# A change to a kernel

A Trainium2 kernel in Tile. Each change is traced through the code before it is run; then its result is given, and at the end why.

## The inputs

The reference program's inputs, by name, type and shape:

~~~text
L0_attn_x: float32 [2, 2048, 256]
L0_attn_W_kv: float32 [256, 64]
L0_attn_g_kv: float32 [64]
L0_attn_W_kdec: float32 [64, 256]
L0_attn_W_vdec: float32 [64, 256]
L0_attn_W_q: float32 [256, 128]
L0_attn_W_qdec: float32 [128, 256]
L0_attn_W_krope: float32 [256, 512]
L0_attn_W_qrope: float32 [128, 512]
L0_attn_W_o: float32 [256, 256]
L0_ffn_w_gate: int32 [768, 256]
L0_ffn_w_up: int32 [768, 256]
L0_ffn_w_down: int32 [256, 768]
~~~

## The kernel

This version passes the check below. Parts that the changes do not touch are left out, as marked.

~~~python
import math
from contextlib import ExitStack
import concourse.bass as bass
import concourse.tile as tile
from concourse import mybir
from concourse.masks import make_identity
from concourse._compat import with_exitstack
FP = mybir.dt.float32
FR = mybir.dt.float32r
I32 = mybir.dt.int32
AF = mybir.ActivationFunctionType
ALU = mybir.AluOpType
AX = mybir.AxisListType
PSUM = bass.MemoryType.PSUM
DRAM = bass.MemoryType.DRAM
P = 128
B, T, C = 2, 2048, 256
NH, HD, RD = 16, 16, 32
KVR, QR = 64, 128
HID = 768
CH = 512
NC = T // CH
# ... lines 23 to 95 stand in the diff
    nc = tc.nc
    const = ctx.enter_context(tc.tile_pool(name="const", bufs=1))
# ... lines 98 to 114 stand in the diff
        return t
    def inverse_sqrt(dst, src, eps):
        nc.gpsimd.tensor_scalar_add(dst, src, eps)
        nc.gpsimd.tensor_tensor(dst, dst, neg_half, ALU.pow)
    def layernorm(dst, src, name):
        stats = small.tile([P, NT, 6], FP, tag="stats", name=f"stats_{name}")
        mv = small.tile([P, NT, 2], FP, tag="mv", name=f"mv_{name}")
        rstd = small.tile([P, NT], FP, tag="rstd", name=f"rstd_{name}")
        for t in range(NT):
            nc.vector.bn_stats(out=stats[:, t, :], in_=src[:, t, :])
            nc.vector.bn_aggr(out=mv[:, t, :], in_=stats[:, t, :])
        inverse_sqrt(rstd, mv[:, :, 1], LN_EPS)
        for t in range(NT):
            nc.vector.tensor_scalar(dst[:, t, :], src[:, t, :], mv[:, t, 0:1], rstd[:, t:t + 1],
                                    ALU.subtract, ALU.mult)
    def transposed(dst, tp, src):
        for d in range(2):
            for t in range(NT):
                nc.tensor.transpose(tp[:, d, t * P:(t + 1) * P], src[:, t, d * P:(d + 1) * P], ident)
        nc.scalar.copy(dst, tp)
    kd, qd = {}, {}
    for b in range(B):
        for g in range(NC):
# ... lines 138 to 155 stand in the diff
        rope = actx.enter_context(tc.tile_pool(name="rope", bufs=3))
# ... lines 157 to 163 stand in the diff
            return w
        def staged(src, shape, name):
            w = rope.tile(shape, FP, tag="tcos" if shape[0] == P else "done", bufs=3 if shape[0] == P else 2, name=name)
            nc.sync.dma_start(out=w, in_=src)
            return w
        w_kv_sb = weight(w_kv, [P, 2, KVR], "w_kv_sb", True)
        w_q_sb = weight(w_q, [P, 2, QR], "w_q_sb", True)
        g_sb = weight(g_kv, [KVR, 1], "g_sb")
        w_kr_raw = [staged(w_kr[d * P:(d + 1) * P, :], [P, NH * 64], f"w_kr_raw_{d}") for d in range(2)]
        cos_sb = acst.tile([P, T], FP, tag="cos", name="cos_sb")
        sin_sb = acst.tile([P, T], FP, tag="sin", name="sin_sb")
# ... lines 175 to 182 stand in the diff
            of = raw.rearrange("p (e h s r) -> p s e h r", e=2, h=8, s=4)
            for s in range(2):
                nc.scalar.copy(to[:, s], of[:, s])
        def content_columns(w, raw):
            nc.gpsimd.tensor_copy(w.rearrange("p (h c) -> p h c", h=NH),
                                  raw.rearrange("p (h c) -> p h c", h=NH)[:, :, RD + 1:RD + 1 + HD])
        w_qr_sb = acst.tile([P, NH * RD], FP, tag="w_qr", name="w_qr_sb")
        w_qc_sb = acst.tile([P, NH * HD], FP, tag="w_qc", name="w_qc_sb")
        w_kc_sb = acst.tile([KVR, NH * HD], FP, tag="w_kc", name="w_kc_sb")
        w_kr_sb = acst.tile([P, 2, NH * RD], FP, tag="w_kr", name="w_kr_sb")
        for d in range(2):
            rope_columns(w_kr_sb[:, d, :], w_kr_raw[d])
        rope_columns(w_qr_sb, w_qh_raw)
        content_columns(w_qc_sb, w_qh_raw)
        content_columns(w_kc_sb, w_kc_raw)
        ones = acst.tile([NH, CH], FP, tag="ones", name="ones")
        nc.vector.memset(ones, 1.0)
        xln, qc, kvc, xns, kvns = {}, {}, {}, {}, {}
# ... lines 201 to 208 stand in the diff
                xln[b, g] = xT = prep.tile([P, 2, CH], FP, tag="xln", name=f"xln_{n}")
                transposed(xT, two(f"tp_{n}"), xns[b, g])
            def compressed():
                xT = xln[b, g]
                ps = two(f"kvq_{n}")
                kv = ps[:, 0, :NT * KVR].rearrange("p (t r) -> p t r", t=NT)
                for t in range(NT):
# ... lines 216 to 221 stand in the diff
                nc.vector.tensor_reduce(ms, sq, AX.X, ALU.add)
# ... lines 223 to 233 stand in the diff
                    nc.tensor.transpose(ktp[:, t * P:(t + 1) * P], kvns[b, g][:, t, :], ident)
                kvc[b, g] = prep.tile([KVR, CH], FP, tag="kvc", name=f"kvc_{n}")
                nc.vector.tensor_scalar(kvc[b, g], ktp, g_sb, None, ALU.mult)
            return norm, turn, compressed, kv_turn
        def project_jobs(b, g):
            n = f"{b}_{g}"
            def rope_job(e, k):
                def job():
                    name = f"{'qk'[k]}_{n}_{e}"
                    ps = two(f"rp_{name}")
                    for s in range(2):
                        cols = slice((2 * e + s) * P, (2 * e + s + 1) * P)
                        if k:
                            for d in range(2):
                                nc.tensor.matmul(ps[:, s, :], lhsT=w_kr_sb[:, d, cols], rhs=xln[b, g][:, d, :],
                                                 start=(d == 0), stop=(d == 1))
                        else:
                            nc.tensor.matmul(ps[:, s, :], lhsT=w_qr_sb[:, cols], rhs=qc[b, g],
                                             start=True, stop=True)
                    cols = slice(g * CH, (g + 1) * CH)
                    tcos = rope.tile([P, 2, CH], FP, tag="tcos", bufs=3, name=f"tcos_{name}")
                    tsin = rope.tile([P, 2, CH], FP, tag="tsin", bufs=2, name=f"tsin_{name}")
                    for t, table in ((tcos, cos_sb), (tsin, sin_sb)):
                        nc.vector.tensor_tensor(t, ps, table[:, cols].unsqueeze(1).to_broadcast([P, 2, CH]),
                                                ALU.mult)
                    nc.gpsimd.tensor_tensor(tcos[:, 0, :], tcos[:, 0, :], tsin[:, 1, :], ALU.subtract)
                    nc.gpsimd.tensor_tensor(tcos[:, 1, :], tcos[:, 1, :], tsin[:, 0, :], ALU.add)
                    for s in range(2):
                        row = HD + s * (RD // 2)
                        nc.sync.dma_start(out=(qd, kd)[k][b, g][8 * e:8 * e + 8, row:row + RD // 2, :],
                                          in_=tcos[:, s, :])
                return job
            def content_job(k):
                def job():
                    ps = two(f"cp_{'qk'[k]}_{n}")
                    for e in range(2):
                        nc.tensor.matmul(ps[:, e, :], lhsT=(w_qc_sb, w_kc_sb)[k][:, e * P:(e + 1) * P],
                                         rhs=(qc, kvc)[k][b, g], start=True, stop=True)
                    done = rope.tile([P, 2, CH], FP, tag="done", bufs=2, name=f"cont_{'qk'[k]}_{n}")
                    nc.scalar.copy(done, ps)
                    for e in range(2):
                        nc.sync.dma_start(out=(qd, kd)[k][b, g][8 * e:8 * e + 8, :HD, :], in_=done[:, e, :])
                    if k:
                        nc.sync.dma_start(out=kd[b, g][:, DIM, :], in_=ones)
                return job
            def v_job():
                v_ps = two(f"v_{n}").rearrange("p a f -> p (a f)")
# ... lines 281 to 290 stand in the diff
        with tc.manual_schedule(engines={mybir.EngineType.PE}):
            for job in chains[0]:
                job()
# ... lines 294 to 299 stand in the diff
                    chain[k]()
                ropes[3]()
                rest[0]()
                if i + 2 < len(chunks):
                    chains[i + 2][0]()
# ... lines 305 to 461 stand in the diff
    nc.tensor.transpose(ltp[:1, :P], largest, ident)
# ... lines 463 to 469 stand in the diff
    x1, x2 = {}, {}
    x1d = {one: dram.tile([P, NT * C], FP, tag="x1d_%d_%d" % one, name="x1d_%d_%d" % one) for one in groups}
    aT = {}
    def turned(b, g):
# ... lines 474 to 480 stand in the diff
        for t in range(NT):
            for d in range(2):
                nc.tensor.matmul(ps[:, t * C:(t + 1) * C], lhsT=aT[b, g][:, d, t * P:(t + 1) * P],
                                 rhs=w_o_sb[:, d, :], start=(d == 0), stop=(d == 1))
        xf = x1[b, g].rearrange("p t d -> p (t d)")
        nc.vector.tensor_tensor(xf, ps, xf, ALU.add)
        nc.sync.dma_start(out=x1d[b, g], in_=xf)
    def split(name, shape, **kw):
        return [fp.tile(shape, FR, tag=f"{name[:2]}_{s}", name=f"{name}_{s}", **kw) for s in ("hi", "lo")]
    def normalized(b, g):
        n = f"f_{b}_{g}"
        xn = fp.tile([P, NT, C], FP, tag="xn", name=f"xn_{n}")
        layernorm(xn, x1[b, g], n)
        tp = big(f"tp_{n}")
        x2[b, g] = hi, lo = split(f"x2_{n}", [P, 2, CH])
        for d in range(2):
            for t in range(NT):
                nc.tensor.transpose(tp[:, d, t * P:(t + 1) * P], xn[:, t, d * P:(d + 1) * P], ident)
        nc.scalar.copy(hi, tp)
        nc.vector.tensor_tensor(lo, tp, hi.bitcast(FP), ALU.subtract)
    parts = {}
    def hidden(b, g, f):
# ... lines 503 to 512 stand in the diff
        h = fp.tile([P, CH], FP, tag="h", name=f"h_{n}")
        nc.vector.scalar_tensor_tensor(h, ps[:, 1, :], WS, s, ALU.mult, ALU.mult)
        nc.scalar.copy(parts[b, g][0][:, f, :], h)
        nc.gpsimd.tensor_tensor(parts[b, g][1][:, f, :], h, parts[b, g][0][:, f, :].bitcast(FP), ALU.subtract)
    def finished(b, g):
        n = f"{b}_{g}"
        ps = big(f"d_{n}").rearrange("p a f -> p (a f)")
        for t in range(NT):
# ... lines 521 to 527 stand in the diff
        nc.sync.dma_start(out=out[b, g * CH:(g + 1) * CH, :].rearrange("(t p) d -> p t d", p=P), in_=y)
    with tc.manual_schedule(engines={mybir.EngineType.PE}):
        turned(*groups[0])
        turned(*groups[1])
        projected(*groups[0])
        projected(*groups[1])
        normalized(*groups[0])
        for i, one in enumerate(groups):
            parts[one] = split("hT_%d_%d" % one, [P, NF, CH])
            for f in range(NF):
                hidden(*one, f)
                if f == 0 and i + 2 < len(groups):
                    turned(*groups[i + 2])
                if f == 1 and i:
                    finished(*groups[i - 1])
                if f == 1 and i + 2 < len(groups):
                    projected(*groups[i + 2])
                if f == 2 and i + 1 < len(groups):
# ... lines 546 to 551 stand in the diff
            gp = gctx.enter_context(tc.tile_pool(name="gp", bufs=1))
            def full(src, shape, name):
                raw = gp.tile(shape, I32, tag="raw", name=f"{name}_raw")
                nc.sync.dma_start(out=raw, in_=src.rearrange("(c p) f -> p c f", p=P))
                w = gp.tile(shape, FP, tag=name, name=name)
                nc.vector.tensor_scalar(w, raw, WS, None, ALU.mult)
                return w
            f_g = full(w_gate_t, [P, 2, HID], "f_g")
            f_u = full(w_up_t, [P, 2, HID], "f_u")
            f_d = full(w_down_t, [P, NF, C], "f_d")
            for b, g in groups:
                n = f"g_{b}_{g}"
                xs = gp.tile([P, NT, C], FP, tag="xs", name=f"xs_{n}")
                nc.sync.dma_start(out=xs.rearrange("p t d -> p (t d)"), in_=x1d[b, g])
                xn = gp.tile([P, NT, C], FP, tag="xn", name=f"xn_{n}")
                layernorm(xn, xs, n)
                xT = gp.tile([P, 2, CH], FP, tag="xT", name=f"xT_{n}")
                transposed(xT, big(f"tp_{n}"), xn)
                hT = gp.tile([P, NF, CH], FP, tag="hT", name=f"hT_{n}")
                for f in range(NF):
                    ps = big(f"gu_{n}_{f}")
                    for k, w in enumerate((f_g, f_u)):
                        for d in range(2):
                            nc.tensor.matmul(ps[:, k, :], lhsT=w[:, d, f * P:(f + 1) * P], rhs=xT[:, d, :],
                                             start=(d == 0), stop=(d == 1))
                    s = gp.tile([P, CH], FP, tag="s", name=f"silu_{n}_{f}")
                    nc.scalar.activation(s, ps[:, 0, :], AF.Silu)
                    nc.vector.tensor_tensor(hT[:, f, :], ps[:, 1, :], s, ALU.mult)
                ps = big(f"d_{n}").rearrange("p a f -> p (a f)")
# ... lines 581 to 588 left out
_OUT = (B, T, C)
def kernel(**inputs):
# ... lines 591 to 594 left out
    def by_head(pairs):
        rows = pairs[0][1].shape[0]
        w = np.zeros((rows, NH, 64), np.float32)
        for first, a in pairs:
# ... lines 599 to 622 left out
    for name, a in arrays.items():
        a = np.ascontiguousarray(a)
        fed[f"in_{name}_dram"] = a
        args.append(nc.dram_tensor(f"in_{name}_dram", a.shape, mybir.dt.from_np(a.dtype), kind="ExternalInput").ap())
    args.append(nc.dram_tensor("out_0_dram", _OUT, FP, kind="ExternalOutput").ap())
# ... lines 628 to 631 left out
~~~

## The check

Each version is built for the chip and then run in the instruction-level simulator with its race detector on. The run must end, and the outputs must be finite and agree with the reference within bounds. A version can fail by a data race, a semaphore race, a deadlock, NaN or inf, wrong values, a read of memory that it has not written, or a refusal by the build. The simulator fills memory that was never written with NaN and refuses most reads of bytes that still belong to an earlier tile. Tile gives a tile its slot at its first write; tiles of one tag take their slots in the order in which the code first writes them, while other ready work may be reordered; a deadlock over slots is found when the kernel is built.

## Change 1, to the kernel above

~~~diff
--- before.py
+++ after.py
@@ -23,73 +23,90 @@
 NT = CH // P
 NU = 4
 VW = HD + 1
+VT = NH * VW + 15
 DIM = HD + RD
 ROWS = DIM + 1
-AHEAD = 3
+QS = 256
+NH2 = T // QS
+EARLY, LAG = 3, 4
+KEPT = (0, 1, 2, 3, 4, 5, 5, 6)
 LN_EPS = 1e-5
 RMS_EPS = 1e-6
 NEG = -3.0e38
 WS = 1.0 / 127.0
 SCALE = 1.0 / math.sqrt(DIM)
-def woven(lead, follow, ahead, slack):
-    due, at = [], 0.0
-    for _, groups, _ in follow:
-        due.append(at)
-        at += sum(sum(c for _, c in jobs) + cost for jobs, _, cost in groups)
-    queue, total, done = [], [], 0.0
-    for i, (jobs, last) in enumerate(lead):
-        queue += [(i, job, c, None) for job, c in jobs]
-        queue[-1] = (*queue[-1][:3], last)
-        done += sum(c for _, c in jobs)
-        total.append(done)
-    place, done, at, owed, count = 0, 0.0, 0.0, 0.0, 0
-    waiting, closing = [], None
+def woven(lead, follow, hooks, early, lag, ahead, slack):
+    slots, first, ends = [], [], {}
+    for i, groups in enumerate(follow):
+        first.append(max(len(slots) - early, 0))
+        for jobs, close, last in groups:
+            slots += [(i, *job) for job in jobs]
+            ends[len(slots) - 1] = close, last
+    cost = [0.0]
+    for slot in slots:
+        cost.append(cost[-1] + slot[3])
+    queue, total = [], []
+    for i, (jobs, chain) in enumerate(lead):
+        queue += [(i, job, c, chain if n == len(jobs) - 1 else None) for n, (job, c) in enumerate(jobs)]
+        total.append((total[-1] if total else 0.0) + sum(c for _, c in jobs))
+    place, done, owed, count = 0, 0.0, 0.0, 0
+    chains, lasts, closing = [], [], []
     def lead_job():
         nonlocal place, done, count
-        i, job, c, last = queue[place]
+        i, job, c, chain = queue[place]
         job()
         place, done, count = place + 1, done + c, count + 1
-        if last:
-            waiting.append((i, count, last))
+        if chain:
+            chains.append([i, count, list(chain)])
+        run(False)
         return c
-    def flush(least):
-        for one in [w for w in waiting if w[1] + least <= count]:
-            waiting.remove(one)
-            one[2]()
+    def run(now, through=-1):
+        for one in list(chains):
+            while one[2]:
+                job, least, most, tensor = one[2][0]
+                waited = count - one[1]
+                if one[0] > through and waited < (least if now or not tensor else most):
+                    break
+                job()
+                one[1] = count
+                del one[2][0]
+            if not one[2]:
+                chains.remove(one)
     def close():
-        nonlocal closing, at
-        flush(4)
-        job, cost, last = closing
+        run(True)
+        job, last = closing.pop(0)[1]
         job()
-        at += cost
-        if last:
-            waiting.append((-1, count, last))
-        closing = None
-    for i, (first, groups, last) in enumerate(follow):
+        for one in lasts:
+            one()
+        lasts[:] = [last] if last else []
+    for k in range(len(slots) + lag):
+        for hook in hooks.get(k, []):
+            hook()
+        i = slots[min(k + early, len(slots) - 1)][0]
         while place < len(queue) and queue[place][0] <= i:
             lead_job()
             owed = 0.0
-        if any(w[0] == i for w in waiting):
-            flush(0)
-        first()
-        for n, (jobs, job, cost) in enumerate(groups):
-            for k, (one, c) in enumerate(jobs):
-                one()
-                count += 1
-                at += c
-                if closing and k == 1:
-                    close()
-                rate = 0.0
-                for m in range(i + 1, min(i + 1 + ahead, len(follow))):
-                    left = max(due[m] - slack - at, 1.0)
-                    rate = max(rate, (total[m] - done) / left)
-                owed += rate * c
-                while place < len(queue) and queue[place][0] <= i + ahead and owed > 0:
-                    owed -= lead_job()
-                flush(6)
-            closing = (job, cost, last if n == len(groups) - 1 else None)
-    close()
-    flush(0)
+        run(False, i)
+        for m in range(k + early if k else 0, k + early + 1):
+            if m < len(slots) and slots[m][1]:
+                slots[m][1]()
+        if k < len(slots):
+            slots[k][2]()
+            count += 1
+            if k in ends:
+                closing.append((k, ends[k]))
+            rate = 0.0
+            for m in range(i + 1, min(i + 1 + ahead, len(follow))):
+                left = max(cost[first[m]] - slack - cost[k + 1], 1.0)
+                rate = max(rate, (total[m] - done) / left)
+            owed += rate * slots[k][3]
+            while place < len(queue) and queue[place][0] <= i + ahead and owed > 0:
+                owed -= lead_job()
+        run(False)
+        if closing and k - closing[0][0] >= lag:
+            close()
+    for one in lasts:
+        one()
 @with_exitstack
 def block_kernel(ctx: ExitStack, tc: tile.TileContext, x, w_kv, g_kv, w_kc, w_v, w_q, w_qh, w_kr, w_o,
                  w_gate_t, w_up_t, w_down_t, cos_t, sin_t, out):
@@ -98,17 +115,15 @@
     dram = ctx.enter_context(tc.tile_pool(name="dram", bufs=1, space=DRAM))
     small = ctx.enter_context(tc.tile_pool(name="small", bufs=3))
     qkv = ExitStack()
-    vpool = qkv.enter_context(tc.tile_pool(name="vpool", side="right", bufs=B * NC))
+    vpool = qkv.enter_context(tc.tile_pool(name="vpool", side="right", bufs=NC + 1))
+    fpool = qkv.enter_context(tc.tile_pool(name="fpool", side="right", bufs=1))
     kpool = qkv.enter_context(tc.tile_pool(name="kpool", side="right", bufs=2 * NC))
-    qpool = qkv.enter_context(tc.tile_pool(name="qpool", side="right", bufs=AHEAD + 3))
+    qpool = qkv.enter_context(tc.tile_pool(name="qpool", side="right", bufs=7))
     ident = const.tile([P, P], FP, tag="ident", name="ident")
     make_identity(nc, ident)
     neg_half = const.tile([P, NT], FP, tag="neg_half", name="neg_half")
     nc.gpsimd.memset(neg_half, -0.5)
-    mask = const.tile([P, CH], FP, tag="mask", name="mask")
-    nc.gpsimd.memset(mask, 0.0)
-    nc.gpsimd.affine_select(out=mask[:, CH - P:], in_=mask[:, CH - P:], compare_op=ALU.is_ge, fill=NEG,
-                            base=0, pattern=[[-1, P]], channel_multiplier=1)
+    w_o_sb = const.tile([P, 2, C], FP, tag="w_o", name="w_o_sb")
     def load_x(pool, b, g, **kw):
         t = pool.tile([P, NT, C], FP, tag="x", name=f"x_{b}_{g}", **kw)
         nc.sync.dma_start(out=t, in_=x[b, g * CH:(g + 1) * CH, :].rearrange("(t p) d -> p t d", p=P))
@@ -138,18 +153,24 @@
             kd[b, g] = dram.tile([NH, ROWS, CH], FP, tag=f"kd_{b}_{g}", name=f"kd_{b}_{g}")
             qd[b, g] = dram.tile([NH, DIM, CH], FP, tag=f"qd_{b}_{g}", name=f"qd_{b}_{g}")
     vv = {}
-    steps = [(b, u, g) for b in range(B) for u in range(NU) for g in range(NC)]
+    vd = {one: dram.tile([P, NT, VT], FP, tag="vd_%d_%d" % one, name="vd_%d_%d" % one) for one in kd}
+    ad = {one: dram.tile([CH, C], FP, tag="ad_%d_%d" % one, name="ad_%d_%d" % one) for one in kd}
+    steps = [(b, u, h) for b in range(B) for u in range(NU) for h in range(NH2)]
     kT, qT = {}, {}
     def load_k(b, u, g):
         kT[b, u, g] = t = kpool.tile([P, 2, CH], FP, tag="kT", name=f"kT_{b}_{u}_{g}")
         for a in range(2):
             src = kd[b, g][4 * u:4 * u + 4].rearrange("(p a) r f -> a r p f", a=2)
             nc.sync.dma_start(out=t[64 * a:64 * a + ROWS], in_=src[a])
-    def load_q(b, u, g):
-        qT[b, u, g] = t = qpool.tile([P, 2, CH], FP, tag="qT", name=f"qT_{b}_{u}_{g}")
+    def load_q(b, u, h):
+        qT[b, u, h] = t = qpool.tile([P, 2, QS], FP, tag="qT", name=f"qT_{b}_{u}_{h}")
+        g, half = divmod(h, 2)
         for a in range(2):
-            src = qd[b, g][4 * u:4 * u + 4].rearrange("(p a) r f -> a r p f", a=2)
+            src = qd[b, g][4 * u:4 * u + 4, :, half * QS:(half + 1) * QS].rearrange("(p a) r f -> a r p f", a=2)
             nc.sync.dma_start(out=t[64 * a:64 * a + DIM], in_=src[a])
+    def load_v(b, g):
+        vv[b, g] = t = vpool.tile([P, NT, VT], FP, tag="v", name=f"v_{b}_{g}")
+        nc.sync.dma_start(out=t, in_=vd[b, g])
     with ExitStack() as actx:
         acst = actx.enter_context(tc.tile_pool(name="acst", bufs=1))
         prep = actx.enter_context(tc.tile_pool(name="prep", bufs=2))
@@ -157,7 +178,7 @@
         ps_two = actx.enter_context(tc.tile_pool(name="ps_two", bufs=4, space=PSUM))
         def two(name):
             return ps_two.tile([P, 2, CH], FP, tag="two", name=name)
-        xt = {(0, 0): load_x(prep, 0, 0)}
+        xt = {(0, 0): load_x(prep, 0, 0, bufs=3)}
         def weight(src, shape, name, split=None):
             w = acst.tile(shape, FP, tag=name, name=name)
             nc.sync.dma_start(out=w, in_=src.rearrange("(c p) f -> p c f", p=P) if split else src)
@@ -175,8 +196,9 @@
         for dst, src in ((cos_sb, cos_t[:RD // 2, :]), (sin_sb, sin_t[RD // 2:, :])):
             nc.sync.dma_start(out=dst, in_=src.unsqueeze(0).to_broadcast([8, RD // 2, T]))
         w_qh_raw = staged(w_qh, [P, NH * 64], "w_qh_raw")
-        xt[0, 1] = load_x(prep, 0, 1)
+        xt[0, 1] = load_x(prep, 0, 1, bufs=3)
         w_v_sb = weight(w_v, [KVR, NH * HD], "w_v_sb")
+        nc.sync.dma_start(out=w_o_sb, in_=w_o.rearrange("(c p) f -> p c f", p=P))
         w_kc_raw = staged(w_kc, [KVR, NH * 64], "w_kc_raw")
         def rope_columns(w, raw):
             to = w.rearrange("p (e s h r) -> p s e h r", e=2, s=2, h=8)
@@ -201,8 +223,6 @@
         def chain_jobs(b, g):
             n = f"{b}_{g}"
             def norm():
-                if (b, g) not in xt:
-                    xt[b, g] = load_x(prep, b, g)
                 xns[b, g] = xn = prep.tile([P, NT, C], FP, tag="xn", name=f"xn_{n}")
                 layernorm(xn, xt[b, g], n)
             def turn():
@@ -216,6 +236,11 @@
                     for d in range(2):
                         nc.tensor.matmul(kv[:, t, :], lhsT=xT[:, d, t * P:(t + 1) * P], rhs=w_kv_sb[:, d, :],
                                          start=(d == 0), stop=(d == 1))
+                for d in range(2):
+                    nc.tensor.matmul(ps[:, 1, :], lhsT=w_q_sb[:, d, :], rhs=xT[:, d, :],
+                                     start=(d == 0), stop=(d == 1))
+                qc[b, g] = prep.tile([P, CH], FP, tag="qc", name=f"qc_{n}")
+                nc.scalar.copy(qc[b, g], ps[:, 1, :])
                 sq = prep.tile([P, NT, KVR], FP, tag="sq", name=f"sq_{n}")
                 nc.scalar.activation(sq, kv, AF.Square, scale=1.0 / math.sqrt(KVR))
                 ms = small.tile([P, NT], FP, tag="ms", name=f"ms_{n}")
@@ -223,11 +248,6 @@
                 inverse_sqrt(ms, ms, RMS_EPS)
                 kvns[b, g] = kvn = prep.tile([P, NT, KVR], FP, tag="sq", name=f"kvn_{n}")
                 nc.vector.tensor_tensor(kvn, kv, ms.unsqueeze(2).to_broadcast([P, NT, KVR]), ALU.mult)
-                for d in range(2):
-                    nc.tensor.matmul(ps[:, 1, :], lhsT=w_q_sb[:, d, :], rhs=xT[:, d, :],
-                                     start=(d == 0), stop=(d == 1))
-                qc[b, g] = prep.tile([P, CH], FP, tag="qc", name=f"qc_{n}")
-                nc.scalar.copy(qc[b, g], ps[:, 1, :])
             def kv_turn():
                 ktp = two(f"ktp_{n}")[:KVR, 0, :]
                 for t in range(NT):
@@ -281,10 +301,11 @@
                 for t in range(NT):
                     nc.tensor.matmul(v_ps[:, t * C:(t + 1) * C], lhsT=kvc[b, g][:, t * P:(t + 1) * P], rhs=w_v_sb,
                                      start=True, stop=True)
-                vv[b, g] = v = vpool.tile([P, NT, NH * VW + 15], FP, tag="v", name=f"v_sb_{n}")
+                v = rope.tile([P, NT, VT], FP, tag="v", bufs=2, name=f"vs_{n}")
                 nc.gpsimd.memset(v, 1.0)
                 nc.scalar.copy(v[:, :, :NH * VW].rearrange("p t (h e) -> p t h e", e=VW)[:, :, :, :HD],
                                v_ps.rearrange("p (t h e) -> p t h e", t=NT, e=HD))
+                nc.sync.dma_start(out=vd[b, g], in_=v)
             return ([rope_job(e, k) for e in range(2) for k in (1, 0)], [content_job(0), content_job(1), v_job])
         chunks = [(b, g) for b in range(B) for g in range(NC)]
         chains = [chain_jobs(*one) for one in chunks]
@@ -294,6 +315,8 @@
             chains[1][0]()
             for i, one in enumerate(chunks):
                 ropes, rest = project_jobs(*one)
+                if i + 2 < len(chunks):
+                    xt[chunks[i + 2]] = load_x(prep, *chunks[i + 2], bufs=3)
                 chain = chains[i + 1][1:] if i + 1 < len(chunks) else [lambda: None] * 3
                 for k in range(3):
                     ropes[k]()
@@ -305,157 +328,188 @@
                 rest[1]()
                 rest[2]()
                 if i == len(chunks) - 3:
+                    for k in range(6):
+                        load_q(*steps[k])
                     for k in range(NC):
-                        load_k(*steps[k])
-                        load_q(*steps[k])
-    fw = ctx.enter_context(tc.tile_pool(name="fw", bufs=1))
-    apool = ctx.enter_context(tc.tile_pool(name="apool", bufs=B * NC))
+                        load_k(0, 0, k)
+                    for k in range(NC + 1):
+                        load_v(*chunks[k])
     ps_big = ctx.enter_context(tc.tile_pool(name="ps_big", bufs=3, space=PSUM))
     ps_acc = ctx.enter_context(tc.tile_pool(name="ps_acc", bufs=1, space=PSUM))
     ps_misc = ctx.enter_context(tc.tile_pool(name="ps_misc", bufs=1, space=PSUM))
     def big(name):
         return ps_big.tile([P, 2, 512], FP, tag="big", name=name)
-    attn = {}
     NF = HID // P
+    wpieces = {}
+    most = const.tile([P, 6], FP, tag="most", name="most")
     with ExitStack() as actx:
-        espool = actx.enter_context(tc.tile_pool(name="espool", side="right", bufs=12))
+        kept = actx.enter_context(tc.tile_pool(name="kept", side="right", bufs=18))
+        espool = actx.enter_context(tc.tile_pool(name="espool", side="right", bufs=6))
+        rpool = actx.enter_context(tc.tile_pool(name="rpool", side="right", bufs=3))
         fin = actx.enter_context(tc.tile_pool(name="fin", side="right", bufs=2))
-        rawp = actx.enter_context(tc.tile_pool(name="rawp", side="right", bufs=1))
-        acc = {}
-        def max_jobs(b, u, g):
-            n = f"{b}_{u}_{g}"
-            mx = []
-            def scores(t, c, p):
-                w = CH if c < g else (t + 1) * P
+        acc, negB, E = {}, {}, {}
+        def tiles(h):
+            n = 2 * h
+            full = [(kt, 0, kt * KEPT[h] % n < KEPT[h]) for kt in range(n)]
+            return full[:2] + [(n, 0, True), (n + 1, P, True)] + full[2:]
+        def score_tile(b, u, h, kt, off, rows, name):
+            ps = big(name)
+            c, j = divmod(kt, NT)
+            q, k = qT[b, u, h], kT[b, u, c]
+            for p in range(2):
+                for a in range(2):
+                    r = slice(64 * a, 64 * a + rows)
+                    nc.tensor.matmul(ps[:, a, p * QS + off:(p + 1) * QS], lhsT=k[r, p, j * P:(j + 1) * P],
+                                     rhs=q[r, p, off:], start=True, stop=True)
+            return ps.rearrange("p a (b q) -> p (a b) q", b=2)
+        def max_jobs(b, u, h):
+            n = f"{b}_{u}_{h}"
+            R = []
+            def scores(kt, off, keep):
                 def job():
-                    if not mx:
-                        mx.append(small.tile([P, 16, NC], FP, tag="mx", name=f"mx_{n}"))
-                    q = qT[b, u, g]
-                    ps = big(f"s_{n}_{t}_{c}_{p}")
-                    for a in range(2):
-                        rows = slice(64 * a, 64 * a + DIM)
-                        nc.tensor.matmul(ps[:, a, :w], lhsT=q[rows, p, t * P:(t + 1) * P],
-                                         rhs=kT[b, u, c][rows, p, :w], start=True, stop=True)
-                    if c < g:
-                        nc.vector.tensor_reduce(
-                            mx[0].rearrange("q (a r) c -> q a r c", a=2)[:, :, p * NT + t, c], ps, AX.X, ALU.max)
+                    ps = score_tile(b, u, h, kt, off, DIM, f"s_{n}_{kt}")
+                    if keep:
+                        E[b, u, h, kt] = e = kept.tile([P, 4, QS], FP, tag="kept", name=f"e_{n}_{kt}")
+                        nc.scalar.copy(e[:, :, off:], ps[:, :, off:])
+                        if kt >= 2 * h:
+                            block = e[:, :, off:off + P]
+                            nc.gpsimd.affine_select(out=block, in_=block, compare_op=ALU.is_ge, fill=NEG, base=0,
+                                                    pattern=[[0, 4], [1, P]], channel_multiplier=-1)
+                            return
+                    if kt == 0:
+                        return
+                    if kt == 1:
+                        R.append(rpool.tile([P, 4, QS], FP, tag="R", name=f"R_{n}"))
+                        nc.vector.tensor_tensor(R[0], E[b, u, h, 0], ps, ALU.max)
                     else:
-                        for a in range(2):
-                            r = (a * 2 + p) * NT + t
-                            nc.vector.tensor_tensor_reduce(
-                                out=ps[:, a, :w], in0=ps[:, a, :w], in1=mask[:, CH - w:], scale=1.0, scalar=NEG,
-                                op0=ALU.add, op1=ALU.max, accum_out=mx[0][:, r, c:c + 1])
-                return job, w / CH
-            negms = []
-            def reduce():
-                negms.append(negm := small.tile([P, 16], FP, tag="negm", name=f"negm_{n}"))
-                nc.vector.tensor_reduce(negm, mx[0][:, :, :g + 1], AX.X, ALU.max, negate=True)
-            def last():
+                        nc.vector.tensor_tensor(R[0], R[0], ps, ALU.max)
+                return job, (QS - off) / QS
+            def diagonal():
+                d0, d1 = E[b, u, h, 2 * h], E[b, u, h, 2 * h + 1]
+                if R:
+                    nc.vector.tensor_tensor(R[0], R[0], d0, ALU.max)
+                    nc.vector.tensor_tensor(R[0][:, :, P:], R[0][:, :, P:], d1[:, :, P:], ALU.max)
+                else:
+                    R.append(rpool.tile([P, 4, QS], FP, tag="R", name=f"R_{n}"))
+                    nc.vector.tensor_copy(R[0][:, :, :P], d0[:, :, :P])
+                    nc.vector.tensor_tensor(R[0][:, :, P:], d0[:, :, P:], d1[:, :, P:], ALU.max)
+            negm = []
+            def across():
+                tp = big(f"Rt_{n}").rearrange("p a (i q) -> p (a i) q", q=P)
+                for i in range(4):
+                    for t in range(2):
+                        nc.tensor.transpose(tp[:, 2 * i + t, :], R[0][:, i, t * P:(t + 1) * P], ident)
+                negm.append(small.tile([P, 8], FP, tag="negm", name=f"negm_{n}"))
+                nc.vector.tensor_reduce(negm[0], tp, AX.X, ALU.max, negate=True)
+            def row():
                 tp = ps_misc.tile([P, 512], FP, tag="misc", name=f"mtp_{n}")
-                nc.tensor.transpose(tp[:16, :P], negms[0], ident)
-                negm_t = small.tile([16, P], FP, tag="negm_t", name=f"negm_t_{n}")
-                nc.vector.tensor_copy(negm_t, tp[:16, :P])
+                nc.tensor.transpose(tp[:8, :P], negm[0], ident)
+                negm_t = small.tile([8, P], FP, tag="negm_t", name=f"negm_t_{n}")
+                nc.vector.tensor_copy(negm_t, tp[:8, :P])
+                nd = dram.tile([8, P], FP, tag=f"nd_{n}", name=f"nd_{n}")
+                nc.sync.dma_start(out=nd, in_=negm_t)
                 for a in range(2):
-                    row = qT[b, u, g][64 * a + DIM:64 * a + DIM + 1]
-                    nc.sync.dma_start(out=row.rearrange("o p (t q) -> o (p t) q", q=P),
-                                      in_=negm_t[8 * a:8 * a + 8, :])
-            full = [scores(t, c, p) for c in range(g) for t in range(NT) for p in range(2)]
-            part = [scores(t, g, p) for t in range(NT) for p in range(2)]
-            order = sorted([((i + 0.5) / len(one), n, i) for n, one in enumerate((full, part))
-                            for i in range(len(one))])
-            jobs = [(full, part)[n][i] for _, n, i in order]
-            job, cost = jobs.pop()
-            return jobs + [(lambda: (job(), reduce()), cost)], last
-        def exp_jobs(b, u, g):
-            n = f"{b}_{u}_{g}"
-            es = {}
-            last_kt = NT * (g + 1) - 1
-            def first(kt):
-                c, j = divmod(kt, NT)
-                return c, j, j * P if c == g else 0
-            def scores(kt, p):
-                c, j, off = first(kt)
+                    to = qT[b, u, h][64 * a + DIM:64 * a + DIM + 1]
+                    nc.sync.dma_start(out=to.rearrange("o p (t q) -> o (p t) q", q=P),
+                                      in_=negm_t[4 * a:4 * a + 4, :])
+                negB[b, u, h] = t = rpool.tile([P, 4, QS], FP, tag="negB", name=f"negB_{n}")
+                nc.sync.dma_start(out=t.rearrange("p i (t q) -> p (i t) q", q=P),
+                                  in_=nd.unsqueeze(0).to_broadcast([P, 8, P]))
+            return [scores(*one) for one in tiles(h)], [(diagonal, 3, 3, False), (across, 3, 6, True),
+                                                        (row, 3, 5, True)]
+        def exp_jobs(b, u, h):
+            n = f"{b}_{u}_{h}"
+            order = tiles(h)
+            def minus(kt, off):
                 def job():
-                    ps = big(f"st_{n}_{kt}_{p}")
-                    for a in range(2):
-                        rows = slice(64 * a, 64 * a + ROWS)
-                        nc.tensor.matmul(ps[:, a, off:], lhsT=kT[b, u, c][rows, p, j * P:(j + 1) * P],
-                                         rhs=qT[b, u, g][rows, p, off:], start=True, stop=True)
-                    es[kt, p] = e = espool.tile([P, 2, CH], FP, tag="es", name=f"es_{n}_{kt}_{p}")
-                    nc.scalar.activation(e[:, :, off:], ps[:, :, off:], AF.Exp, scale=SCALE)
-                    if c == g:
-                        block = e[:, :, off:off + P]
-                        nc.gpsimd.affine_select(out=block, in_=block, compare_op=ALU.is_ge, fill=0.0, base=0,
-                                                pattern=[[0, 2], [1, P]], channel_multiplier=-1)
-                return job, (CH - off) / CH
-            def values(*kts):
+                    e = E[b, u, h, kt]
+                    nc.gpsimd.tensor_tensor(e[:, :, off:], e[:, :, off:], negB[b, u, h][:, :, off:], ALU.add)
+                return job
+            def slot(kt, off, keep):
                 def job():
-                    if kts[0] == 0:
-                        acc[b, u, g] = ps_acc.tile([P, CH], FP, tag="acc", name=f"acc_{n}")
-                    for kt in kts:
-                        c, j, off = first(kt)
+                    if keep:
+                        e = E[b, u, h, kt]
+                        nc.scalar.activation(e[:, :, off:], e[:, :, off:], AF.Exp, scale=SCALE)
+                    else:
+                        ps = score_tile(b, u, h, kt, off, ROWS, f"st_{n}_{kt}")
+                        E[b, u, h, kt] = e = espool.tile([P, 4, QS], FP, tag="es", name=f"es_{n}_{kt}")
+                        nc.scalar.activation(e, ps, AF.Exp, scale=SCALE)
+                return (minus(kt, off) if keep else None), job, 0.5 * (QS - off) / QS + (0.0 if keep else 1.0)
+            def values(part):
+                def job():
+                    if part[0] == order[0]:
+                        acc[b, u, h] = ps_acc.tile([P, CH], FP, tag="acc", name=f"acc_{n}")
+                    for one in part:
+                        kt, off, _ = one
+                        c, j = divmod(kt, NT)
                         for p in range(2):
                             for a in range(2):
-                                h = 4 * u + 2 * p + a
+                                head = 4 * u + 2 * p + a
                                 r0 = 32 * (2 * p + a)
-                                nc.tensor.matmul(acc[b, u, g][r0:r0 + 32, off:],
-                                                 lhsT=vv[b, c][:, j, h * VW:h * VW + 32],
-                                                 rhs=es[kt, p][:, a, off:], start=(kt == 0), stop=(kt == last_kt),
-                                                 tile_position=(0, r0))
-                return job, sum((CH - first(kt)[2]) / CH for kt in kts) + 0.5
+                                nc.tensor.matmul(acc[b, u, h][r0:r0 + 32, off:QS],
+                                                 lhsT=vv[b, c][:, j, head * VW:head * VW + 32],
+                                                 rhs=E[b, u, h, kt][:, 2 * a + p, off:], start=(one == order[0]),
+                                                 stop=(one == order[-1]), tile_position=(0, r0))
+                        E.pop((b, u, h, kt))
+                    if part[-1] == order[-1]:
+                        gather()
+                return job
             ats = []
             def gather():
-                ats.append(fin.tile([P, CH], FP, tag="at", name=f"at_{n}"))
-                nc.scalar.copy(ats[0], acc[b, u, g])
+                ats.append(fin.tile([P, QS], FP, tag="at", name=f"at_{n}"))
+                nc.scalar.copy(ats[0], acc[b, u, h][:, :QS])
             def normalize():
-                at = ats[0]
                 tp = ps_misc.tile([P, 512], FP, tag="misc", name=f"otp_{n}")
-                for t in range(NT):
-                    nc.tensor.transpose(tp[:, t * P:(t + 1) * P], at[:, t * P:(t + 1) * P], ident)
-                o = tp.rearrange("p (t h e) -> p t h e", t=NT, e=32)
-                rec = small.tile([P, NT, 4], FP, tag="rec", name=f"rec_{n}")
+                for t in range(2):
+                    nc.tensor.transpose(tp[:, t * P:(t + 1) * P], ats[0][:, t * P:(t + 1) * P], ident)
+                o = tp[:, :QS].rearrange("p (t h e) -> p t h e", t=2, e=32)
+                rec = small.tile([P, 2, 4], FP, tag="rec", name=f"rec_{n}")
                 nc.vector.reciprocal(rec, o[:, :, :, HD])
-                if u == 0:
-                    attn[b, g] = apool.tile([P, NT, C], FP, tag="attn", name=f"attn_{b}_{g}")
-                nc.vector.tensor_tensor(
-                    attn[b, g][:, :, u * 64:(u + 1) * 64].rearrange("p t (h e) -> p t h e", e=HD),
-                    o[:, :, :, :HD], rec.unsqueeze(3).to_broadcast([P, NT, 4, HD]), ALU.mult)
-            groups = []
-            for c in range(g + 1):
-                kts = range(c * NT, (c + 1) * NT)
-                job, cost = values(*kts)
-                if c == g:
-                    job = lambda job=job: (job(), gather())
-                groups.append(([scores(kt, p) for kt in kts for p in range(2)], job, cost))
-            return groups, normalize
-        def loads(i):
-            if i + AHEAD + 2 < len(steps):
-                load_q(*steps[i + AHEAD + 2])
-            if i + NC < len(steps):
-                load_k(*steps[i + NC])
-        for i in range(NC, AHEAD + 2):
-            load_q(*steps[i])
-        lead = [max_jobs(*s) for s in steps]
-        follow = [(lambda i=i: loads(i), *exp_jobs(*s)) for i, s in enumerate(steps)]
-        most = const.tile([P, 6], FP, tag="most", name="most")
-        def whole(src, shape, name, n):
-            w = fw.tile(shape, FR, tag=name, name=name)
-            part = shape[1] // 2
-            for i in range(2):
-                raw = rawp.tile([P, part, shape[2]], I32, tag="wraw", name=f"{name}_raw_{i}")
-                nc.sync.dma_start(out=raw, in_=src[i * part * P:(i + 1) * part * P, :].rearrange(
-                    "(c p) f -> p c f", p=P))
-                nc.vector.tensor_copy(w[:, i * part:(i + 1) * part, :], raw)
-                nc.vector.tensor_reduce(most[:, 2 * n + i:2 * n + i + 1], raw, AX.XY, ALU.max,
-                                        apply_absolute_value=True)
-            return w
-        w_g = whole(w_gate_t, [P, 2, HID], "w_g", 0)
-        w_u = whole(w_up_t, [P, 2, HID], "w_u", 1)
-        w_d = whole(w_down_t, [P, NF, C], "w_d", 2)
-        w_o_sb = fw.tile([P, 2, C], FP, tag="w_o", name="w_o_sb")
-        nc.sync.dma_start(out=w_o_sb, in_=w_o.rearrange("(c p) f -> p c f", p=P))
+                y = fin.tile([P, 2, 4, HD], FP, tag="o", name=f"o_{n}")
+                nc.vector.tensor_tensor(y, o[:, :, :, :HD], rec.unsqueeze(3).to_broadcast([P, 2, 4, HD]), ALU.mult)
+                g, half = divmod(h, 2)
+                nc.sync.dma_start(
+                    out=ad[b, g][half * QS:(half + 1) * QS, u * 64:(u + 1) * 64].rearrange("(t p) c -> p t c", p=P),
+                    in_=y.rearrange("p t h e -> p t (h e)"))
+            size = -(-len(order) // -(-len(order) // 4))
+            parts = [order[i:i + size] for i in range(0, len(order), size)]
+            return [([slot(*one) for one in part], values(part), normalize if part is parts[-1] else None)
+                    for part in parts]
+        hooks, at = {}, 0
+        for i, (b, u, h) in enumerate(steps):
+            todo = []
+            if i + 6 < len(steps):
+                todo.append(lambda i=i: load_q(*steps[i + 6]))
+            unit = b * NU + u + 1
+            if h % 2 == 0 and unit < B * NU:
+                todo.append(lambda unit=unit, g=h // 2: load_k(*divmod(unit, NU), g))
+            if b and u == 0 and 1 <= h < NC:
+                todo.append(lambda b=b, h=h: load_v(b, h))
+            hooks.setdefault(at, []).extend(todo)
+            at += 2 * h + 2
+        def piece(k, place):
+            name, src, rows = (("w_g", w_gate_t, 1), ("w_u", w_up_t, 1), ("w_d", w_down_t, 3))[k // 2]
+            row = k % 2 * rows * P
+            shape = [P, rows, HID // rows]
+            def load():
+                raw.append(espool.tile(shape, I32, tag="es", name=f"raw_{k}"))
+                nc.sync.dma_start(out=raw[0], in_=src[row:row + rows * P, :].rearrange("(c p) f -> p c f", p=P))
+            def convert():
+                wpieces[name, k % 2] = w = place(shape, f"{name}_{k % 2}")
+                nc.vector.tensor_copy(w, raw[0])
+                nc.vector.tensor_reduce(most[:, k:k + 1], raw[0], AX.XY, ALU.max, apply_absolute_value=True)
+            raw = []
+            return load, convert
+        places = [lambda shape, name: kpool.tile(shape, FR, tag="kT", name=name)] * 4
+        places.append(lambda shape, name: vpool.tile(shape, FR, tag="v", name=name))
+        places.append(lambda shape, name: fpool.tile(shape, FR, tag="wd", name=name))
+        last_unit = sum(2 * h + 2 for _, _, h in steps[:-NH2])
+        for k, place in enumerate(places):
+            load, convert = piece(k, place)
+            hooks.setdefault(last_unit + 8 + 6 * k, []).append(load)
+            hooks.setdefault(last_unit + 11 + 6 * k, []).append(convert)
         with tc.manual_schedule(engines={mybir.EngineType.PE}):
-            woven(lead, follow, AHEAD, 16.0)
+            woven([max_jobs(*s) for s in steps], [exp_jobs(*s) for s in steps], hooks, EARLY, LAG, 4, 11.0)
     largest = small.tile([P, 1], FP, tag="largest", name="largest")
     nc.vector.tensor_reduce(largest, most, AX.X, ALU.max)
     ltp = ps_misc.tile([P, 512], FP, tag="misc", name="ltp")
@@ -463,7 +517,6 @@
     nc.vector.tensor_reduce(largest[:1], ltp[:1, :P], AX.X, ALU.max)
     wide = const.tile([1, 1], I32, tag="wide", name="wide")
     nc.vector.tensor_scalar(wide, largest[:1], 4096.0, None, ALU.is_gt)
-    qkv.close()
     late = ExitStack()
     fp = late.enter_context(tc.tile_pool(name="fp", bufs=2))
     groups = [(b, g) for b in range(B) for g in range(NC)]
@@ -474,7 +527,9 @@
         n = f"o_{b}_{g}"
         x1[b, g] = load_x(fp, b, g, bufs=4)
         aT[b, g] = fp.tile([P, 2, CH], FP, tag="aT", name=f"aT_{n}")
-        transposed(aT[b, g], big(f"tp_{n}"), attn[b, g])
+        at = fp.tile([P, NT, C], FP, tag="at", name=f"at_{n}")
+        nc.sync.dma_start(out=at, in_=ad[b, g].rearrange("(t p) c -> p t c", p=P))
+        transposed(aT[b, g], big(f"tp_{n}"), at)
     def projected(b, g):
         n = f"o_{b}_{g}"
         ps = big(f"ps_{n}").rearrange("p a f -> p (a f)")
@@ -503,10 +558,10 @@
         n = f"{b}_{g}_{f}"
         cols = slice(f * P, (f + 1) * P)
         ps = big(f"gu_{n}")
-        for k, w in enumerate((w_g, w_u)):
+        for k, w in enumerate(("w_g", "w_u")):
             for d in range(2):
                 for s in range(2):
-                    nc.tensor.matmul(ps[:, k, :], lhsT=w[:, d, cols], rhs=x2[b, g][s][:, d, :],
+                    nc.tensor.matmul(ps[:, k, :], lhsT=wpieces[w, d][:, 0, cols], rhs=x2[b, g][s][:, d, :],
                                      start=(d == 0 and s == 0), stop=(d == 1 and s == 1))
         s = fp.tile([P, CH], FP, tag="s", name=f"silu_{n}")
         nc.scalar.activation(s, ps[:, 0, :], AF.Silu, scale=WS)
@@ -521,7 +576,8 @@
             for f in range(NF):
                 for s in range(2):
                     nc.tensor.matmul(ps[:, t * C:(t + 1) * C], lhsT=parts[b, g][s][:, f, t * P:(t + 1) * P],
-                                     rhs=w_d[:, f, :], start=(f == 0 and s == 0), stop=(f == NF - 1 and s == 1))
+                                     rhs=wpieces["w_d", f // 3][:, f % 3, :], start=(f == 0 and s == 0),
+                                     stop=(f == NF - 1 and s == 1))
         y = fp.tile([P, NT, C], FP, tag="y", name=f"y_{n}")
         nc.vector.scalar_tensor_tensor(y.rearrange("p t d -> p (t d)"), ps, WS,
                                        x1[b, g].rearrange("p t d -> p (t d)"), ALU.mult, ALU.add)
@@ -546,6 +602,7 @@
                     normalized(*groups[i + 1])
         finished(*groups[-1])
     late.close()
+    qkv.close()
     some = nc.values_load(wide[0:1, 0:1], min_val=0, max_val=1)
     with tc.If(some > 0):
         with ExitStack() as gctx:
~~~

### Trace

1. The hunks in order.
 - Constants and `woven`: new `VT`, `QS=256`, `EARLY, LAG = 3, 4`, `KEPT`; a slot-based scheduler with hooks.
 - Pools: `vpool` 5, new `fpool`, `qpool` 7; `mask` removed, `w_o_sb` moved to `const`.
 - DRAM `vd`, `ad`; `load_q` takes half chunks; new `load_v`.
 - Prep phase: x loads prefetched with bufs=3, the q projection moved ahead of the square, v staged through `rope` into `vd`.
 - Attention: pools `kept` (18), `espool` (6), `rpool` (3), `fin`; scores computed keys-on-partitions, kept in SBUF, maxima transposed, `negB` broadcast through `nd`.
 - Weights in six pieces stored in `kT`, `v` and `wd` slots, raw pieces in `es`; `wpieces` read later.
 - Late phase: `at` loaded from `ad`; `qkv.close()` moved after `late.close()`.

2. Prep. Does moving the q projection hurt the kv half? `kv` lies in `ps[:, 0, :]` and q in `ps[:, 1, :]`, one 2 KiB bank each, so the `start` flag of one clears no bits of the other. Closed. `vd` is written whole, since `memset(v, 1.0)` covers the padding before the copy. At i == 5, `load_v` reads chunks 0 to 4, whose `v_job` has been traced. Closed.

3. Layout. `score_tile` puts row group `a` in bank `a`, so the two row tiles never share a bank; the Trainium skill's PSUM page says that different row tiles cannot access the same bank at the same time. With `off=128` only columns 128 to 255 are written, and only `ps[:, :, off:]` is read. `E` is indexed `2*a+p`, `negm_t` has row `4a+2p+t`, and the `row` DMA and `negB` use the same order. For h≥1, kt=0 is always kept (0 < KEPT) and kt=1 never (KEPT < 2h), so `E[b, u, h, 0]` exists when `R[0]` is first written, and the vector operation has one PSUM input. The order agrees.

4. Accumulator and v. `start=(one == order[0])` falls on kt=0 with off=0, which covers all of 0:256. The last head reads 255 to 287 = VT. Closed. PSUM is 6+1+1 = 8 banks.

5. q and k slots. Can the lead ask for a `qT` not loaded? At the start of step j, loads reach j+6. The lead reaches i+4, with i = step of slot k+3, at most j+2 (just before an h=0 step of two slots). Step j+6 is loaded. The slot it takes belonged to step j−1, whose score slots are all earlier. Closed.

6. `es` slots. A part of up to four slots closes four slots after its end, so eight slots are open. With h=6 followed by h=7, the non-kept count in such a window is at most 5, and a raw piece makes 6. Closed.

7. `kept` slots, 18 of them. A kept tile is written by `nc.scalar.copy(e[:, :, off:], ps[:, :, off:])` in the lead, and released only after `values`. Step h takes 2 + KEPT[h]: 2, 3, 4, 5, 6, 7, 7, 8. Could the lead ask for more than 18 before the first `values`? That needs `woven` by hand.
 - Follow costs: a kept full tile 0.5, a non-kept 1.5, the half diagonal 0.25. Steps 0 to 5 cost 0.75, 2.75, 4.75, 6.75, 8.75, 10.75.
 - Lead costs: 1.5, 3.5, 5.5, 7.5, 9.5, 11.5; cumulative 1.5, 5, 10.5, 18, 27.5, 39.
 - `first[4]` is step 4's first slot less 3, cost 15 − 3.5 = 11.5; less slack 11 it is 0.5. Hence `left` is clamped to 1 for m=4 from the start.

8. First trips.
 - k=0: `slots[3]` is in step 1, so steps 0 and 1 are led at once (5 kept). After slot 0, rate is (27.5−5)/1 = 22.5, owed 11.25. All of step 2 and seven tiles of step 3 (0, 1, 6, 7, 2, 3, 4) run, owed −0.75, done 17. Kept: 14.
 - k=1: slot cost 0.25, rate 10.5, owed 1.875. Step 3's tile 5 and step 4's tile 0 run, owed −0.125. Kept: 15.
 - k=2: slot cost 0.5, rate 8.5, owed 4.125. Step 4's tiles 1, 8, 9, 2, 3 run; tiles 8, 9, 2 are kept. Kept: 18, done 23.5, owed −0.375.
 - k=3: slot cost 1.5, rate 4, owed 5.625. Step 4's tiles 4 (kept, 19th), 5, 6 (kept, 20th), 7 run, leaving 1.625. i is now 2, so m and the queue reach step 6; step 5's tile 0 (kept, 21st) leaves 0.625, and step 5's tile 1 runs.

9. Is any kept slot free by then? The first part is step 0's two tiles, ending at slot 1. `if closing and k - closing[0][0] >= lag` first holds at k=5, after the k=3 lead. Chains run by `run` free no `E` tile. So no `values` precedes tiles 19 to 21 in trace order.

10. Does the surplus merely wait? `ps_big` has bufs=3. The copies of step 4's tiles 4 and 6 and step 5's tile 0 each lack a `kept` slot, so each holds its `big` tile. Tiles 5 and 7 are consumed by the vector max and pass through whatever buffer is left. Step 5's tile 1 then needs a fourth `big` tile. The tensor engine runs inside `tc.manual_schedule(engines={mybir.EngineType.PE})`, so the `values` matmuls at k=5 cannot pass that score matmul. Kept slots wait for `values`, `values` waits behind the score, the score waits for a `big` slot, and that waits for a copy needing a kept slot. The cycle closes. `across` also takes a `big` tile for the chains, which adds pressure only.

11. Does the unit boundary agree? Near the end of step 7, m=12 is due at 0.5 past step 8's start, so steps 8 to 12 ask 2+3+4+5+6 = 20 while step 7 still holds 2 or 3. The excess recurs, so the start is not an oddity of k=0.

12. Remaining places. Weight pieces take `kT` slots of unit 6, the `v` slot of (0, 3) and `fpool`, all already drained; `qkv.close()` comes after the last `wpieces` read. `ad` is written for every u and half before `turned`. None gives a fault.

13. Weighing: the demand for 21 kept tiles against 18 slots, with three `big` buffers and a fixed tensor order, is met on every schedule and while the kernel is built. The forecast is a deadlock over slots.

Verdict before the run: it deadlocks (chance of passing: 8 in 100).

### Result

The version deadlocked.

~~~text
DeadlockException: Deadlock detected!
Tile kT_0_2_0_3047 (needed by I-3048, InstDMACopy from kernel.py::164) is waiting for a slot of tag 'kT' of pool 'kpool' (bufs=8); all of that tag's slots are held by kT_0_0_0_1047, kT_0_0_1_1050, kT_0_0_2_1053, kT_0_0_3_1056, kT_0_1_0_1284, kT_0_1_1_1682, kT_0_1_2_2015, kT_0_1_3_2412.
Tile v_1_1_7385 (needed by I-7386, InstDMACopy from kernel.py::173) is waiting for a slot of tag 'v' of pool 'vpool' (bufs=5); all of that tag's slots are held by v_0_0_1059, v_0_1_1061, v_0_2_1063, v_0_3_1065, v_1_0_1067.
Tile qT_0_1_1_1835 (needed by I-1836, InstDMACopy from kernel.py::170) is waiting for a slot of tag 'qT' of pool 'qpool' (bufs=7); all of that tag's slots are held by qT_0_0_2_1035, qT_0_0_3_1038, qT_0_0_4_1041, qT_0_0_5_1044, qT_0_0_6_1281, qT_0_0_7_1524, qT_0_1_0_1679.
Tile e_0_0_4_4_1595 (needed by I-1596, InstTensorCopy from kernel.py::373) is waiting for a slot of tag 'kept' of pool 'kept' (bufs=18); all of that tag's slots are held by e_0_0_0_0_1292, e_0_0_0_1_1302, e_0_0_1_0_1312, e_0_0_1_2_1326, e_0_0_1_3_1339, e_0_0_2_0_1397, e_0_0_2_2_1431, e_0_0_2_4_1411, e_0_0_2_5_1421, e_0_0_3_0_1445, e_0_0_3_2_1481, e_0_0_3_4_1495, e_0_0_3_6_1459, e_0_0_3_7_1471, e_0_0_4_0_1522, e_0_0_4_2_1573, e_0_0_4_8_1543, e_0_0_4_9_1553.
Tile s_0_0_4_7_1623 (needed by I-1624, InstMatmult from kernel.py::362) is waiting for a slot of tag 'big' of pool 'ps_big' (bufs=3); all of that tag's slots are held by s_0_0_4_4_1590, s_0_0_4_5_1609, s_0_0_4_6_1615.
If the tiles on a line above must be live at the same time, raise bufs= for their tag or give some of them another tag.
  line 685, in kernel: with tile.TileContext(nc) as tc:
~~~

## Trying a fix

Steps 8 and 9 found that `e_0_0_4_4` is the 19th tile for the 18 slots of `kept`, and by the message `s_0_0_4_7` meets three held `big` tiles before any `values`. Step 11's boundary recurs, so the optional lead in `woven` must stop while all 18 tiles are held.

~~~diff
--- before.py
+++ after.py
@@ -31,4 +31,5 @@
 EARLY, LAG = 3, 4
 KEPT = (0, 1, 2, 3, 4, 5, 5, 6)
+KEEP = 18
 LN_EPS = 1e-5
 RMS_EPS = 1e-6
@@ -36,5 +37,5 @@
 WS = 1.0 / 127.0
 SCALE = 1.0 / math.sqrt(DIM)
-def woven(lead, follow, hooks, early, lag, ahead, slack):
+def woven(lead, follow, hooks, early, lag, ahead, slack, room):
     slots, first, ends = [], [], {}
     for i, groups in enumerate(follow):
@@ -101,5 +102,5 @@
                 rate = max(rate, (total[m] - done) / left)
             owed += rate * slots[k][3]
-            while place < len(queue) and queue[place][0] <= i + ahead and owed > 0:
+            while place < len(queue) and queue[place][0] <= i + ahead and owed > 0 and room():
                 owed -= lead_job()
         run(False)
@@ -344,9 +345,10 @@
     most = const.tile([P, 6], FP, tag="most", name="most")
     with ExitStack() as actx:
-        kept = actx.enter_context(tc.tile_pool(name="kept", side="right", bufs=18))
+        kept = actx.enter_context(tc.tile_pool(name="kept", side="right", bufs=KEEP))
         espool = actx.enter_context(tc.tile_pool(name="espool", side="right", bufs=6))
         rpool = actx.enter_context(tc.tile_pool(name="rpool", side="right", bufs=3))
         fin = actx.enter_context(tc.tile_pool(name="fin", side="right", bufs=2))
         acc, negB, E = {}, {}, {}
+        held = set()
         def tiles(h):
             n = 2 * h
@@ -371,4 +373,5 @@
                     if keep:
                         E[b, u, h, kt] = e = kept.tile([P, 4, QS], FP, tag="kept", name=f"e_{n}_{kt}")
+                        held.add((b, u, h, kt))
                         nc.scalar.copy(e[:, :, off:], ps[:, :, off:])
                         if kt >= 2 * h:
@@ -452,4 +455,5 @@
                                                  stop=(one == order[-1]), tile_position=(0, r0))
                         E.pop((b, u, h, kt))
+                        held.discard((b, u, h, kt))
                     if part[-1] == order[-1]:
                         gather()
@@ -510,5 +514,6 @@
             hooks.setdefault(last_unit + 11 + 6 * k, []).append(convert)
         with tc.manual_schedule(engines={mybir.EngineType.PE}):
-            woven([max_jobs(*s) for s in steps], [exp_jobs(*s) for s in steps], hooks, EARLY, LAG, 4, 11.0)
+            woven([max_jobs(*s) for s in steps], [exp_jobs(*s) for s in steps], hooks, EARLY, LAG, 4, 11.0,
+                  lambda: len(held) < KEEP)
     largest = small.tile([P, 1], FP, tag="largest", name="largest")
     nc.vector.tensor_reduce(largest, most, AX.X, ALU.max)
~~~

An optional lead job adds at most one kept tile, so it ends at 18 or fewer. The unguarded lead peaks at 13, when h=5 (7 tiles) joins all 6 of h=4. No memory is added. The remaining risk is in `rpool`: four `R` tiles can briefly be wanted for three slots at a unit boundary, but `across` needs only a free `big` tile then, and a late `negB` write blocks no earlier work. Faults in later phases could still appear. Chance of passing: 77 in 100.

The patched version passed the check.

The run confirms that bounding the optional lead by `len(held)` removes the deadlock; the patched version was not run on a chip. The patch cures the fault. It gives up some lead overlap whenever 18 kept tiles are held, while the 18 slots and `slack` of 11 stay. `room` does not bound `R` and `negB`, three slots each in `rpool`. The forecast's peak of 13 and its four `R` tiles are hand counts that no run printed.

## Why change 1 failed

The rule, from the code and the message: a kept tile traced beyond the `bufs` of `kept`, ahead of the `values` that frees a slot, leaves its copy blocked and its `big` tile pinned. The build deadlocks when such copies and the work ordered behind them hold all three `big` slots while a matmul ahead of that `values` in the fixed tensor order needs one. A surplus that leaves a `big` slot for every such matmul would only wait; keeping the count within `bufs` is sufficient.

Before the change the lead stored only maxima in `mx`. No lead tile waited for `values`, and the `es` tiles were written by the follow jobs themselves. `kept` brought in that dependence, and `woven` bounded the lead by cost and by `ahead` in steps, not by the number of kept tiles.

On a chip. The build stops while the instructions are being ordered, so no program exists and nothing reaches a chip.

The trace in hindsight. The forecast was right. Steps 8 and 9 decided it: their counts 14, 15, 18 and tile 4 of step 4 as the 19th recount correctly and match the held list.

Step 10 is false in "Tiles 5 and 7 are consumed by the vector max and pass" and "Step 5's tile 1 then needs a fourth `big` tile". It is also false in letting step 5's tile 0 hold a `big` tile: the tensor order stops at `s_0_0_4_7`, before that tile's score. The message shows `s_0_0_4_5` held with the tiles on either side of it. Likely tile 4's max was ordered behind its blocked copy out of the same banks, and tile 5's max follows through `R[0]`; the message does not name this pair.

The recurrence in step 11 was not run without the guard. The patched version passed its unit boundaries with `room` in force, so that excess stays a hand count.

To carry over. When a rate-driven schedule lets a lead phase keep tiles that a later phase frees, run the first trips by hand and compare tiles kept before the first freeing job with `bufs`. Then follow which PSUM slots the blocked copy pins in front of that job in the tensor order.
